# Retimed attention pipeline: step order inside a slot, head and group evacuation slots, and placement of the value projections in the 64-wide stages

A Trainium2 kernel in raw Bass, reviewed for correctness before it was run.

## The reference

~~~python
import numpy as np
import jax
import jax.numpy as jnp
def _softmax(x, axis=-1):
    return jax.nn.softmax(x, axis=axis)
def _gelu(x):
    return jax.nn.gelu(x, approximate=True)
def _silu(x):
    return jax.nn.silu(x)
def _sigmoid(x):
    return jax.nn.sigmoid(x)
def _layernorm(x, axis=-1, eps=1e-05):
    m = jnp.mean(x, axis=axis, keepdims=True)
    v = jnp.var(x, axis=axis, keepdims=True)
    return (x - m) / jnp.sqrt(v + eps)
def _scatter_add(tgt, idx, src, axis=0):
    return tgt.at[idx].add(src)
def _segment_sum(src, seg, n):
    return jax.ops.segment_sum(src, seg, n)
kernel_name = 'mk_xattn_seq_d2_seqx_r2_52de28'
def setup_inputs(seed: int=0):
    np.random.seed(seed)
    _w = jnp.asarray
    def _rec_inputs():
        import jax
        import jax.numpy as jnp
        _rk = jax.random.key(seed)
        x = 7.22e-05 + 1 * jax.random.normal(jax.random.fold_in(_rk, 1), (8, 512, 512), jnp.float32)
        _lenS = 512 - jax.random.randint(jax.random.fold_in(_rk, 7), (8,), 0, max(1, 512 // 4) + 1, jnp.int32)
        _lenS2 = 512 - jax.random.randint(jax.random.fold_in(_rk, 8), (8,), 0, max(1, 512 // 4) + 1, jnp.int32)
        _ctx_1024P = jax.random.normal(jax.random.fold_in(_rk, 11), (8, 16, 512), jnp.float32)
        _ctx_1024c = jax.random.dirichlet(jax.random.fold_in(_rk, 511), 0.3 * jnp.ones((16,), jnp.float32), (8, 512))
        _ctx_1024t = jnp.einsum('bsk,bkd->bsd', _ctx_1024c, _ctx_1024P)
        _ctx_1024t = _ctx_1024t * jax.lax.rsqrt(jnp.mean(jnp.square(_ctx_1024t)) + 1e-12) * 0.953939
        ctx_1024 = 4.13588e-05 + 0.999923 * (_ctx_1024t + 0.3 * jax.random.normal(jax.random.fold_in(_rk, 611), (8, 512, 512), jnp.float32))
        fside_Bx1xSxS2_0 = -1.47943e-05 + 1.00017 * jax.random.normal(jax.random.fold_in(_rk, 12), (8, 1, 512, 512), jnp.float32)
        _validS = jnp.arange(512)[None, :] < _lenS[:, None]
        _validS2 = jnp.arange(512)[None, :] < _lenS2[:, None]
        _causal = jnp.tril(jnp.ones((512, 512), dtype=bool))
        mask_Bx1x1xS2_ik0 = jnp.where(jnp.broadcast_to(_validS2[:, None, None, :], (8, 1, 1, 512)), 0, 1).astype(jnp.int32)
        mask_1x1xSxS_ik0 = jnp.where(jnp.broadcast_to(_validS[0:1, None, None, :], (1, 1, 512, 512)), 0, 1).astype(jnp.int32)
        return (x, ctx_1024, fside_Bx1xSxS2_0, mask_Bx1x1xS2_ik0, mask_1x1xSxS_ik0)
    x, ctx_1024, fside_Bx1xSxS2_0, mask_Bx1x1xS2_ik0, mask_1x1xSxS_ik0 = _rec_inputs()
    def _L0_xattn_setup():
        import jax, jax.numpy as jnp
        import numpy as np
        N_HEAD = 16
        D_IN = 512
        D_K = 64
        D_V = 64
        LN_EPS = 1e-06
        NEG_INF = -1000000000.0
        key = jax.random.key(seed)
        ks = jax.random.split(key, 11)
        B, L = (4, 1024)
        q = jax.random.normal(ks[0], (B, L, D_IN), dtype=jnp.float32)
        k = jax.random.normal(ks[1], (B, L, D_IN), dtype=jnp.float32)
        v = jax.random.normal(ks[2], (B, L, D_IN), dtype=jnp.float32)
        add_attn = jax.random.normal(ks[3], (B, 1, L, L), dtype=jnp.float32)
        mask = jax.random.randint(ks[4], (B, 1, 1, L), 0, 2, dtype=jnp.int32)
        s = 1.0 / np.sqrt(D_IN)
        w_q = jax.random.normal(ks[5], (D_IN, N_HEAD * D_K), dtype=jnp.float32) * s
        w_k = jax.random.normal(ks[6], (D_IN, N_HEAD * D_K), dtype=jnp.float32) * s
        w_v = jax.random.normal(ks[7], (D_IN, N_HEAD * D_V), dtype=jnp.float32) * s
        w_o = jax.random.normal(ks[8], (N_HEAD * D_V, D_IN), dtype=jnp.float32) * s
        ln_g = jnp.ones((D_IN,), dtype=jnp.float32)
        ln_b = jnp.zeros((D_IN,), dtype=jnp.float32)
        return {'q': q, 'k': k, 'v': v, 'add_attn': add_attn, 'mask': mask, 'w_q': w_q, 'w_k': w_k, 'w_v': w_v, 'w_o': w_o, 'ln_g': ln_g, 'ln_b': ln_b}
    _L0_xattn_all = _L0_xattn_setup()
    _L0_xattn_in = {k: v for k, v in _L0_xattn_all.items() if k in ('w_q', 'w_k', 'w_v', 'w_o', 'ln_g', 'ln_b')}
    del _L0_xattn_all
    def _L1_xattn_setup():
        import jax, jax.numpy as jnp
        import numpy as np
        DIM = 512
        HEADS = 16
        HEAD_DIM = DIM // HEADS
        NEG = -1e+30
        EPS = 1e-05
        def _linear(x, w, b):
            return jnp.einsum('bnd,od->bno', x, w) + b
        def _mha(x, ctx, wq, bq, wk, bk, wv, bv, wo, bo, mask):
            B, N, D = x.shape
            M = ctx.shape[1]
            q = _linear(x, wq, bq).reshape(B, N, HEADS, HEAD_DIM).transpose(0, 2, 1, 3)
            k = _linear(ctx, wk, bk).reshape(B, M, HEADS, HEAD_DIM).transpose(0, 2, 1, 3)
            v = _linear(ctx, wv, bv).reshape(B, M, HEADS, HEAD_DIM).transpose(0, 2, 1, 3)
            scores = jnp.einsum('bhqd,bhkd->bhqk', q, k) / np.sqrt(HEAD_DIM).astype(np.float32)
            if mask is not None:
                scores = jnp.where(mask == 0, NEG, scores)
            attn = jax.nn.softmax(scores, axis=-1)
            out = jnp.einsum('bhqk,bhkd->bhqd', attn, v)
            out = out.transpose(0, 2, 1, 3).reshape(B, N, D)
            return _linear(out, wo, bo)
        def _ln(x, g, b):
            mu = jnp.mean(x, axis=-1, keepdims=True)
            var = jnp.mean(jnp.square(x - mu), axis=-1, keepdims=True)
            return (x - mu) * jax.lax.rsqrt(var + EPS) * g + b
        key = jax.random.key(seed)
        ks = jax.random.split(key, 24)
        B, N, M = (2, 1024, 512)
        s = 0.02
        d = {'x': jax.random.normal(ks[0], (B, N, DIM), jnp.float32), 'memory': jax.random.normal(ks[1], (B, M, DIM), jnp.float32), 'mask': jnp.tril(jnp.ones((N, N), jnp.int32))[None, None]}
        i = 2
        for p in ['sa', 'ca']:
            for nm in ['q', 'k', 'v', 'o']:
                d[f'{p}_w{nm}'] = jax.random.normal(ks[i], (DIM, DIM), jnp.float32) * s
                i += 1
                d[f'{p}_b{nm}'] = jnp.zeros((DIM,), jnp.float32)
        d['ff_w1'] = jax.random.normal(ks[i], (4 * DIM, DIM), jnp.float32) * s
        i += 1
        d['ff_b1'] = jnp.zeros((4 * DIM,), jnp.float32)
        d['ff_w2'] = jax.random.normal(ks[i], (DIM, 4 * DIM), jnp.float32) * s
        i += 1
        d['ff_b2'] = jnp.zeros((DIM,), jnp.float32)
        for j in (1, 2, 3):
            d[f'ln{j}_g'] = jnp.ones((DIM,), jnp.float32)
            d[f'ln{j}_b'] = jnp.zeros((DIM,), jnp.float32)
        return d
    _L1_xattn_all = _L1_xattn_setup()
    _L1_xattn_in = {k: v for k, v in _L1_xattn_all.items() if k in ('sa_wq', 'sa_bq', 'sa_wk', 'sa_bk', 'sa_wv', 'sa_bv', 'sa_wo', 'sa_bo', 'ca_wq', 'ca_bq', 'ca_wk', 'ca_bk', 'ca_wv', 'ca_bv', 'ca_wo', 'ca_bo', 'ff_w1', 'ff_b1', 'ff_w2', 'ff_b2', 'ln1_g', 'ln1_b', 'ln2_g', 'ln2_b', 'ln3_g', 'ln3_b')}
    del _L1_xattn_all
    return {'x': x, 'ctx_1024': ctx_1024, 'fside_Bx1xSxS2_0': fside_Bx1xSxS2_0, 'mask_Bx1x1xS2_ik0': mask_Bx1x1xS2_ik0, 'mask_1x1xSxS_ik0': mask_1x1xSxS_ik0, 'L0_xattn_w_q': _L0_xattn_in['w_q'], 'L0_xattn_w_k': _L0_xattn_in['w_k'], 'L0_xattn_w_v': _L0_xattn_in['w_v'], 'L0_xattn_w_o': _L0_xattn_in['w_o'], 'L0_xattn_ln_g': _L0_xattn_in['ln_g'], 'L0_xattn_ln_b': _L0_xattn_in['ln_b'], 'L1_xattn_sa_wq': _L1_xattn_in['sa_wq'], 'L1_xattn_sa_bq': _L1_xattn_in['sa_bq'], 'L1_xattn_sa_wk': _L1_xattn_in['sa_wk'], 'L1_xattn_sa_bk': _L1_xattn_in['sa_bk'], 'L1_xattn_sa_wv': _L1_xattn_in['sa_wv'], 'L1_xattn_sa_bv': _L1_xattn_in['sa_bv'], 'L1_xattn_sa_wo': _L1_xattn_in['sa_wo'], 'L1_xattn_sa_bo': _L1_xattn_in['sa_bo'], 'L1_xattn_ca_wq': _L1_xattn_in['ca_wq'], 'L1_xattn_ca_bq': _L1_xattn_in['ca_bq'], 'L1_xattn_ca_wk': _L1_xattn_in['ca_wk'], 'L1_xattn_ca_bk': _L1_xattn_in['ca_bk'], 'L1_xattn_ca_wv': _L1_xattn_in['ca_wv'], 'L1_xattn_ca_bv': _L1_xattn_in['ca_bv'], 'L1_xattn_ca_wo': _L1_xattn_in['ca_wo'], 'L1_xattn_ca_bo': _L1_xattn_in['ca_bo'], 'L1_xattn_ff_w1': _L1_xattn_in['ff_w1'], 'L1_xattn_ff_b1': _L1_xattn_in['ff_b1'], 'L1_xattn_ff_w2': _L1_xattn_in['ff_w2'], 'L1_xattn_ff_b2': _L1_xattn_in['ff_b2'], 'L1_xattn_ln1_g': _L1_xattn_in['ln1_g'], 'L1_xattn_ln1_b': _L1_xattn_in['ln1_b'], 'L1_xattn_ln2_g': _L1_xattn_in['ln2_g'], 'L1_xattn_ln2_b': _L1_xattn_in['ln2_b'], 'L1_xattn_ln3_g': _L1_xattn_in['ln3_g'], 'L1_xattn_ln3_b': _L1_xattn_in['ln3_b']}
def reference(x, ctx_1024, fside_Bx1xSxS2_0, mask_Bx1x1xS2_ik0, mask_1x1xSxS_ik0, L0_xattn_w_q, L0_xattn_w_k, L0_xattn_w_v, L0_xattn_w_o, L0_xattn_ln_g, L0_xattn_ln_b, L1_xattn_sa_wq, L1_xattn_sa_bq, L1_xattn_sa_wk, L1_xattn_sa_bk, L1_xattn_sa_wv, L1_xattn_sa_bv, L1_xattn_sa_wo, L1_xattn_sa_bo, L1_xattn_ca_wq, L1_xattn_ca_bq, L1_xattn_ca_wk, L1_xattn_ca_bk, L1_xattn_ca_wv, L1_xattn_ca_bv, L1_xattn_ca_wo, L1_xattn_ca_bo, L1_xattn_ff_w1, L1_xattn_ff_b1, L1_xattn_ff_w2, L1_xattn_ff_b2, L1_xattn_ln1_g, L1_xattn_ln1_b, L1_xattn_ln2_g, L1_xattn_ln2_b, L1_xattn_ln3_g, L1_xattn_ln3_b):
    import jax
    import jax.numpy as jnp
    def _L0_xattn_ref(q, k, v, add_attn, mask, w_q, w_k, w_v, w_o, ln_g, ln_b):
        import jax, jax.numpy as jnp
        import numpy as np
        N_HEAD = 16
        D_IN = 512
        D_K = 64
        D_V = 64
        LN_EPS = 1e-06
        NEG_INF = -1000000000.0
        B, L, _ = q.shape
        residual = q
        qh = (q @ w_q).reshape(B, L, N_HEAD, D_K).transpose(0, 2, 1, 3)
        kh = (k @ w_k).reshape(B, L, N_HEAD, D_K).transpose(0, 2, 1, 3)
        vh = (v @ w_v).reshape(B, L, N_HEAD, D_V).transpose(0, 2, 1, 3)
        scale = 1.0 / jnp.sqrt(jnp.asarray(D_K, dtype=qh.dtype))
        attn = jnp.einsum('bhqd,bhkd->bhqk', qh * scale, kh) + add_attn
        attn = jnp.where(mask == 0, jnp.asarray(NEG_INF, attn.dtype), attn)
        attn = jax.nn.softmax(attn, axis=-1)
        out = jnp.einsum('bhqk,bhkd->bhqd', attn, vh)
        out = out.transpose(0, 2, 1, 3).reshape(B, L, N_HEAD * D_V)
        out = out @ w_o + residual
        mu = jnp.mean(out, axis=-1, keepdims=True)
        var = jnp.mean(jnp.square(out - mu), axis=-1, keepdims=True)
        out = (out - mu) / jnp.sqrt(var + LN_EPS) * ln_g + ln_b
        return out
    def _L1_xattn_ref(x, memory, mask, sa_wq, sa_bq, sa_wk, sa_bk, sa_wv, sa_bv, sa_wo, sa_bo, ca_wq, ca_bq, ca_wk, ca_bk, ca_wv, ca_bv, ca_wo, ca_bo, ff_w1, ff_b1, ff_w2, ff_b2, ln1_g, ln1_b, ln2_g, ln2_b, ln3_g, ln3_b):
        import jax, jax.numpy as jnp
        import numpy as np
        DIM = 512
        HEADS = 16
        HEAD_DIM = DIM // HEADS
        NEG = -1e+30
        EPS = 1e-05
        def _linear(x, w, b):
            return jnp.einsum('bnd,od->bno', x, w) + b
        def _mha(x, ctx, wq, bq, wk, bk, wv, bv, wo, bo, mask):
            B, N, D = x.shape
            M = ctx.shape[1]
            q = _linear(x, wq, bq).reshape(B, N, HEADS, HEAD_DIM).transpose(0, 2, 1, 3)
            k = _linear(ctx, wk, bk).reshape(B, M, HEADS, HEAD_DIM).transpose(0, 2, 1, 3)
            v = _linear(ctx, wv, bv).reshape(B, M, HEADS, HEAD_DIM).transpose(0, 2, 1, 3)
            scores = jnp.einsum('bhqd,bhkd->bhqk', q, k) / np.sqrt(HEAD_DIM).astype(np.float32)
            if mask is not None:
                scores = jnp.where(mask == 0, NEG, scores)
            attn = jax.nn.softmax(scores, axis=-1)
            out = jnp.einsum('bhqk,bhkd->bhqd', attn, v)
            out = out.transpose(0, 2, 1, 3).reshape(B, N, D)
            return _linear(out, wo, bo)
        def _ln(x, g, b):
            mu = jnp.mean(x, axis=-1, keepdims=True)
            var = jnp.mean(jnp.square(x - mu), axis=-1, keepdims=True)
            return (x - mu) * jax.lax.rsqrt(var + EPS) * g + b
        x = _ln(x + _mha(x, x, sa_wq, sa_bq, sa_wk, sa_bk, sa_wv, sa_bv, sa_wo, sa_bo, mask), ln1_g, ln1_b)
        x = _ln(x + _mha(x, memory, ca_wq, ca_bq, ca_wk, ca_bk, ca_wv, ca_bv, ca_wo, ca_bo, None), ln2_g, ln2_b)
        h = jax.nn.relu(_linear(x, ff_w1, ff_b1))
        x = _ln(x + _linear(h, ff_w2, ff_b2), ln3_g, ln3_b)
        return x
    x = _L0_xattn_ref(x, ctx_1024, ctx_1024, fside_Bx1xSxS2_0, mask_Bx1x1xS2_ik0, L0_xattn_w_q, L0_xattn_w_k, L0_xattn_w_v, L0_xattn_w_o, L0_xattn_ln_g, L0_xattn_ln_b)
    x = _L1_xattn_ref(x, ctx_1024, mask_1x1xSxS_ik0, L1_xattn_sa_wq, L1_xattn_sa_bq, L1_xattn_sa_wk, L1_xattn_sa_bk, L1_xattn_sa_wv, L1_xattn_sa_bv, L1_xattn_sa_wo, L1_xattn_sa_bo, L1_xattn_ca_wq, L1_xattn_ca_bq, L1_xattn_ca_wk, L1_xattn_ca_bk, L1_xattn_ca_wv, L1_xattn_ca_bv, L1_xattn_ca_wo, L1_xattn_ca_bo, L1_xattn_ff_w1, L1_xattn_ff_b1, L1_xattn_ff_w2, L1_xattn_ff_b2, L1_xattn_ln1_g, L1_xattn_ln1_b, L1_xattn_ln2_g, L1_xattn_ln2_b, L1_xattn_ln3_g, L1_xattn_ln3_b)
    return x
_drawn_inputs = setup_inputs
def setup_inputs(seed=0):
    import zlib
    import numpy as np
    out = dict(_drawn_inputs(seed))
    spreads = {'L0_xattn_ln_g': (1.0, 0.2),
     'L0_xattn_ln_b': (0.0, 0.1),
     'L1_xattn_sa_bq': (0.0, 0.8),
     'L1_xattn_sa_bk': (0.0, 0.8),
     'L1_xattn_sa_bv': (0.0, 0.1),
     'L1_xattn_sa_bo': (0.0, 0.1),
     'L1_xattn_ca_bq': (0.0, 0.8),
     'L1_xattn_ca_bk': (0.0, 0.8),
     'L1_xattn_ca_bv': (0.0, 0.1),
     'L1_xattn_ca_bo': (0.0, 0.1),
     'L1_xattn_ff_b1': (0.0, 0.1),
     'L1_xattn_ff_b2': (0.0, 0.1),
     'L1_xattn_ln1_g': (1.0, 0.2),
     'L1_xattn_ln1_b': (0.0, 0.1),
     'L1_xattn_ln2_g': (1.0, 0.2),
     'L1_xattn_ln2_b': (0.0, 0.1),
     'L1_xattn_ln3_g': (1.0, 0.2),
     'L1_xattn_ln3_b': (0.0, 0.1)}
    factors = {'L1_xattn_sa_wq': 8.0,
     'L1_xattn_sa_wk': 8.0,
     'L1_xattn_ca_wq': 7.865,
     'L1_xattn_ca_wk': 7.731}
    for name, (base, spread) in spreads.items():
        noise = np.random.default_rng([zlib.crc32(name.encode()), seed]).standard_normal(out[name].shape)
        drawn = base * np.exp(spread * noise) if base else spread * noise
        out[name] = jnp.asarray(drawn.astype(out[name].dtype))
    for name, factor in factors.items():
        out[name] = (out[name] * factor).astype(out[name].dtype)
    return out
~~~

## The kernel before

This version passed the check below.

Parts that the change does not touch are left out, as marked.

~~~python
from contextlib import ExitStack, contextmanager
B, S, D, FF = 8, 512, 512, 2048
P = 128
NT = S // P
KT = D // P
NF = FF // P
AD = 512
NG = AD // P
COL = {"SA": 0, "CA": 12, "FF": 24, "ZERO": 40}
NCOL = 40
CONSTS = 4
ROW = {"L0": 0, "SA": 1, "CA": 2, "FF": 3}
class Stage:
    def __init__(self, name, dk, block, src, res, dst, context, bias, norm, eps, rows, cols):
        self.name, self.dk, self.block = name, dk, block
        self.src, self.res, self.dst = src, res, dst
        self.context, self.bias, self.norm, self.eps = context, bias, norm, eps
        self.rows, self.cols = rows, cols
        self.heads = AD // dk
        self.per_group = P // dk
        self.steps = self.heads * NT
        self.scale = float(dk) ** -0.5
STAGES = [
    Stage("L0a", 64, 0, "x", "x", "half", True, "side", False, 0.0, None, "ZERO"),
    Stage("L0b", 64, 4, "x", "half", "x1", True, "side", True, 1e-6, "L0", "ZERO"),
    Stage("SA", 32, 8, "x1", "x1", "x2", False, "mask", True, 1e-5, "SA", "SA"),
    Stage("CA", 32, 12, "x2", "x2", "x3", True, None, True, 1e-5, "CA", "CA"),
]
FF_BLOCK, FF_EPS = 16, 1e-5
STEPS = [
    "PROB",
    "P_LO",
    "X_LO",
    "J_LO",
    "EXP",
    "SCORE",
    "SIDE",
    "MAX",
    "PV",
    "TURN",
    "X_TURN",
    "P_HI",
    "X_HI",
    "HEAD_LO",
    "HEAD_SUM",
    "GROUP_HI",
    "GROUP_LO",
    "J_HI",
    "C_HI",
    "C_LO",
    "STACK",
    "RES",
    "OUT_SUM",
    "STATS",
    "VAR",
    "NORM",
    "ROWMASK",
    "JOB",
    "LOAD_X", "LOAD_C", "LOAD_MASK", "LOAD_SIDE", "LOAD_RES",
    "STORE",
]
def timetable(st):
    T, NH = st.steps, st.heads
    wide = st.dk == 64
    ev = []
    def add(slot, step, what=0):
        ev.append((slot, step, what))
    def job(name, slots):
        for part, slot in enumerate(slots):
            add(slot, "JOB", (name, part))
        if name[0] != "OUT":
            add(slots[-1] + 1, "J_HI", name)
            add(slots[-1] + 2, "J_LO", name)
    for s in range(T):
        add(s, "SCORE", s)
        add(s, "MAX", s)
        add(s + 1, "EXP", s)
        add(s + 2, "PROB", s)
        add(s + 3, "TURN", s)
        add(s + 3, "P_HI", s)
        add(s + 4, "P_LO", s)
    for h in range(NH):
        for kt in range(NT):
            add(NT * h + (9, 9, 10, 10)[kt], "PV", (h, kt))
        add(NT * h + 11, "HEAD_LO", h)
        add(NT * h + 12, "HEAD_SUM", h)
        if h % st.per_group == st.per_group - 1:
            add(NT * h + 13, "GROUP_HI", h // st.per_group)
            add(NT * h + 14, "GROUP_LO", h // st.per_group)
        for piece in range(3):
            first = (-4, -3, -2) if wide else (-3, -2, -2)
            add(NT * h + (first[piece] if h % st.per_group == 0 else piece - 5), "STACK", (h, piece))
    span = T // NG
    for g in range(NG):
        at = span * (g - 1) + (0 if wide else 8)
        job(("Q", g), [at, at, at + 1, at + 1])
        k_at = at + (1 if wide else 2)
        job(("K", g), [k_at, k_at, k_at + 1, k_at + 1])
    if wide:
        job(("V", 0, 0), [4, 4, 5, 5])
        job(("V", 0, 1), [6, 6, 7, 7])
        job(("V", 1, 0), [10, 10, 11, 11])
        job(("V", 1, 1), [11, 11, 12, 12])
    else:
        job(("V", 0, 0), [0, 1, 2, 3])
        job(("V", 0, 1), [4, 5, 6, 7])
        job(("V", 1, 0), [28, 29, 30, 31])
        job(("V", 1, 1), [32, 33, 34, 35])
    for tt in range(NT):
        x_at = -12 + tt if wide else -18 + tt + 2 * (tt // 2)
        add(x_at, "X_TURN", tt)
        add(x_at, "X_HI", tt)
        add(x_at + 1, "X_LO", tt)
        add(x_at - 6 if tt < 2 else x_at - (1 if wide else 3), "LOAD_X", tt)
        if st.context:
            c_at = x_at + (tt // 2 if wide else 1)
            add(c_at, "C_HI", tt)
            add(c_at + 1, "C_LO", tt)
            add(c_at - 7 if tt < 2 else c_at - 2, "LOAD_C", tt)
        step = 1 if wide else 2
        out = T + (13 + tt if wide else 12 + 3 * tt)
        job(("OUT", tt), [out] * 4 if wide else [out, out, out + 1, out + 1])
        add(T + 4 + tt, "LOAD_RES", tt)
        add(T + 8 + tt, "RES", tt)
        add(out + step, "OUT_SUM", tt)
        if st.norm:
            add(out + step + 1, "STATS", tt)
            add(out + step + 2, "VAR", tt)
        add(out + step + (4 if wide else 5), "NORM", tt)
        add(out + step + (5 if wide else 6), "STORE", tt)
        if st.bias == "side":
            add(tt - 4, "LOAD_SIDE", tt)
            add(tt - 1, "SIDE", tt)
    if st.bias == "side":
        add(-10, "LOAD_MASK")
        add(-6, "ROWMASK")
    return sorted(ev, key=lambda e: (e[0], STEPS.index(e[1])))
def body_steps(st, prev, nxt):
    T = st.steps
    ev = []
    for slot, step, what in timetable(st):
        off = -1 if slot >= T else 1 if slot < 0 else 0
        if off == 0 or (prev if off < 0 else nxt):
            ev.append((slot % T, STEPS.index(step), step, what, off))
    return [e[2:] for e in sorted(ev, key=lambda e: (e[0], e[1], e[4]))]
def prologue(st):
    return [(step, what, 0) for slot, step, what in timetable(st) if slot < 0]
def drain(st):
    return [(step, what, 0) for slot, step, what in timetable(st) if slot >= st.steps]
class Tally:
    def __init__(self, sem, unit=1, credit=0):
        self.sem, self.unit, self.credit = sem, unit, credit
        self.n, self.per, self.turn, self.marks = 0, 0, None, {}
    def next(self):
        self.n += 1
        return self.n - 1
    def mark(self, name):
        self.marks[name] = self.n - 1
    def marked(self, name):
        return self.marks.get(name)
    def done(self, n):
        v = self.unit * (n + 1) + self.credit
        return v if self.turn is None else self.turn * (self.per * self.unit) + v
class RingTally(Tally):
    def __init__(self, sems, unit=16, credit=0):
        Tally.__init__(self, None, unit, credit)
        self.sems = sems
    def slot(self, n):
        return n % len(self.sems)
    def sem_of(self, n):
        return self.sems[n % len(self.sems)]
    def done(self, n):
        R = len(self.sems)
        v = self.unit * (n // R + 1) + self.credit
        return v if self.turn is None else self.turn * (self.per // R * self.unit) + v
@contextmanager
def turns(eng, count, tallies):
    first = [t.n for t, _ in tallies]
    with eng.Fori(0, count) as r:
        for t, per in tallies:
            t.per, t.turn = per, r
        yield r
    for (t, per), n in zip(tallies, first):
        assert t.n - n == per, (t.sem, t.n - n, per)
        t.turn = None
        t.n += per * (count - 1)
        t.marks = {k: v + per * (count - 1) for k, v in t.marks.items()}
def build(nc, x, ctx_t, side, key_mask, pair_mask, w, rows, cols, out):
    import concourse.bass as bass
    from concourse import mybir
    F32, F32R, I32 = mybir.dt.float32, mybir.dt.float32r, mybir.dt.int32
    ALU, ACT = mybir.AluOpType, mybir.ActivationFunctionType
    BIG = 3.0e38
    FILL = 1.0e30
    dram = {"x": x, "out": out}
    for name in ("half", "x1", "x2", "x3"):
        dram[name] = nc.dram_tensor(name, (B, S, D), F32, kind="Internal").ap()
    with ExitStack() as stack:
        def sb(name, shape, dt=F32):
            return stack.enter_context(nc.sbuf_tensor(name, shape, dt))
        def sem(name):
            return stack.enter_context(nc.semaphore(name))
        W = sb("W", [P, 8, KT, D], F32R)
        R = sb("R", [P, 8, KT, D], F32R)
        cT = R[:, 0:2]
        VAL = R[:, 2:4].rearrange("p a k n -> p (a k n)").rearrange("p (k n) -> p k n", k=NT)
        PT = [R[:, 4 + 2 * i:6 + 2 * i] for i in range(2)]
        xT = sb("xT", [P, 2, KT, S], F32R)
        RAW = sb("RAW", [P, 4, D])
        xs, cs = RAW[:, 0:2], RAW[:, 2:4]
        QK = sb("QK", [P, 4, S], F32R)
        QS = sb("QS", [P, 2, 3, S], F32R)
        PR = sb("PR", [P, 4, S])
        FB = sb("FB", [P, NT, S])
        OT = sb("OT", [P, 2, NG, S], F32R)
        OG = sb("OG", [P, S])
        Y = sb("Y", [P, NT, D])
        ROWS = sb("ROWS", [P, 3, D])
        COLS = sb("COLS", [P, NCOL + NG])
        MN = sb("MN", [P, 8])
        SM = sb("SM", [P, 8])
        RS = sb("RS", [P, 8])
        ID = sb("ID", [P, P])
        ST = sb("ST", [P, NT, 6])
        MV = sb("MV", [P, NT, 2])
        VE = sb("VE", [P, NT])
        RD = sb("RD", [P, NT])
        CONST = sb("CONST", [P, 3])
        EPS = {1e-6: 1, 1e-5: 2}
        HF = PR
        HH, HL = QK[:, :], QS.rearrange("p r c n -> p (r c) n")[:, 0:4]
        psS = stack.enter_context(nc.psum_tensor("psS", [P, 2, 512], F32))
        psT = stack.enter_context(nc.psum_tensor("psT", [P, 3, 512], F32))
        psJ = stack.enter_context(nc.psum_tensor("psJ", [P, 2, 512], F32))
        psV = stack.enter_context(nc.psum_tensor("psV", [P, 512], F32))
        xs_full = [sem(f"xs_full{i}") for i in range(2)]
        ws_full = [sem(f"ws_full{i}") for i in range(4)]
        cs_full = [sem(f"cs_full{i}") for i in range(2)]
        side_full = [sem(f"side_full{i}") for i in range(NT)]
        mask_full = sem("mask_full")
        rows_full = sem("rows_full")
        y_full = [sem(f"y_full{i}") for i in range(NT)]
        y_stored = [sem(f"y_stored{i}") for i in range(NT)]
        const_ready = sem("const_ready")
        ident_ready = sem("ident_ready")
        ident_zero = sem("ident_zero")
        x_hi = sem("x_hi")
        w_hi = sem("w_hi")
        w_lo = sem("w_lo")
        cs_hi = sem("cs_hi")
        cs_lo = sem("cs_lo")
        s_full = sem("s_full")
        s_evac = sem("s_evac")
        exp_done = sem("exp_done")
        recip_done = sem("recip_done")
        p_ready = sem("p_ready")
        stacked = sem("stacked")
        t_full = sem("t_full")
        t_hi = sem("t_hi")
        t_evac = sem("t_evac")
        pv_full = sem("pv_full")
        pv_half = sem("pv_half")
        pv_evac = sem("pv_evac")
        o_hi = sem("o_hi")
        o_lo = sem("o_lo")
        j_full = sem("j_full")
        j_hi = sem("j_hi")
        j_evac = sem("j_evac")
        mask_ready = sem("mask_ready")
        side_ready = sem("side_ready")
        res_ready = sem("res_ready")
        mv_ready = sem("mv_ready")
        var_eps = sem("var_eps")
        rstd = sem("rstd")
        y_norm = sem("y_norm")
        y_gain = sem("y_gain")
        y_done = sem("y_done")
        y_sum = sem("y_sum")
        conv_done = sem("conv_done")
        u_full = sem("u_full")
        h_full = sem("h_full")
        h_hi = sem("h_hi")
        h_lo = sem("h_lo")
        h_used = sem("h_used")
        acc_evac = sem("acc_evac")
        gate_dve = sem("gate_dve")
        gate_pool = sem("gate_pool")
        def w_part(b, part):
            return (W if b < 4 else R)[:, 2 * (b % 4) + part]
        def f32(ap):
            return ap.bitcast(F32)
        def counts(st):
            T, H = st.steps, st.heads
            return dict(xs=NT, x_hi=NT, cs=KT, cs_hi=KT, cs_lo=KT, s=T, s_full=T, exp=T, recip=T, p=T, t=T, t_hi=T,
                        pv=H, pv_half=H, pv_evac=H, o_hi=NG, o_lo=NG, j=2 * NG + 3 * NT, j_own=2 * NG + 3 * NT,
                        j_hi=2 * NG + NT, stack=H, pieces=3 * H, mask=1, mask_ready=1, side=NT, side_ready=NT, res=NT, y=NT, mv=NT,
                        var=NT, rstd=NT, y_norm=NT, gain=NT, y_done=NT, y_sum=NT)
        def turned(st, k):
            return psT[:, 1 if k == st.steps - 1 else k % 3]
        def bias_col(st, which, g):
            return COL[st.cols] + (0 if st.cols == "ZERO" else "QKV".index(which) * NG) + g
        def value_part(st, name, part):
            half, pair, n = name[1], name[2], st.heads // 2
# ... lines 304 to 432 left out
        def _(pe):
# ... lines 434 to 459 left out
            for st in STAGES:
# ... lines 461 to 493 left out
                def values(h, kt):
# ... lines 495 to 505 left out
                    if kt == NT - 1:
                        mm.then_inc(pv_full, 1)
                def job(name, part):
                    if part == 0:
                        n = tal["j"].next()
# ... lines 511 to 535 left out
                def run(steps, batch):
                    for step, k, _ in steps:
                        if step == "SCORE":
                            score(k)
                        elif step == "TURN":
                            turn(k)
                        elif step == "X_TURN":
                            x_turn(k, psJ, "j", j_evac, j_full)
                            tal["j"].mark(("x", k))
                        elif step == "PV":
                            values(*k)
                        elif step == "JOB":
                            job(*k)
                        elif step == "C_LO":
                            tal["cs_lo"].next()
                            tal["cs_lo"].mark(k)
                        elif step == "GROUP_LO":
                            tal["o_lo"].next()
                            tal["o_lo"].mark(k)
# ... lines 555 to 595 left out
        def _(act):
# ... lines 597 to 612 left out
            for st in STAGES:
# ... lines 614 to 621 left out
                def projection_hi(name):
                    n = tal["j"].next()
                    tal["j"].mark(name)
                    kind, g = name[0], name[1]
                    used = tal["stack"].marked((g - 1) % NG * st.per_group + st.per_group - 1)
                    if kind == "Q" and used is not None:
                        act.wait_ge(stacked, tal["stack"].done(used))
# ... lines 629 to 635 left out
                def head_lo(h):
                    g, j = divmod(h, st.per_group)
                    n = tal["pv"].next()
                    act.wait_ge(pv_full, tal["pv"].done(n))
# ... lines 640 to 650 left out
                def run(steps, batch):
                    for step, k, _ in steps:
# ... lines 653 to 665 left out
                        elif step == "C_HI":
                            split_hi(cT[:, 0, k], cs, "cs", cs_hi)
                        elif step == "HEAD_LO":
                            head_lo(k)
                        elif step == "HEAD_SUM":
                            tal["pv_evac"].next()
                        elif step == "GROUP_HI":
                            group_hi(k)
                        elif step == "J_HI":
                            projection_hi(k)
                        elif step == "OUT_SUM":
# ... lines 677 to 706 left out
        def _(dve):
# ... lines 708 to 758 left out
            for st in STAGES:
# ... lines 760 to 803 left out
                def head_sum(h):
                    j = h % st.per_group
                    n = tal["pv_half"].next()
                    og = OG[j * dk:(j + 1) * dk, :]
# ... lines 808 to 828 left out
                def run(steps, batch):
                    for step, k, _ in steps:
# ... lines 831 to 854 left out
                        elif step == "MAX":
                            largest(k)
                        elif step == "HEAD_SUM":
                            head_sum(k)
                        elif step == "GROUP_LO":
                            group_lo(k)
                        elif step == "J_LO":
                            projection_lo(k)
                        elif step == "C_LO":
# ... lines 864 to 923 left out
        def _(pool):
# ... lines 925 to 960 left out
            for st in STAGES:
# ... lines 962 to 965 left out
                def stack_piece(h, piece):
                    if piece == 0:
                        if h % st.per_group == 0:
                            split = tal["j"].marked(("K", h // st.per_group))
                            pool.wait_ge(j_evac, tal["j"].done(split))
                        used = tal["s"].marked((h - 2) % st.heads * NT + NT - 1)
# ... lines 972 to 975 left out
                    issued("pieces")
                    dk, j = st.dk, h % st.per_group
                    src = f32(QK[j * dk:(j + 1) * dk])
                    dst = QS[:, h % 2]
# ... lines 980 to 982 left out
                def run(steps, batch):
                    for step, k, _ in steps:
                        if step == "SCORE":
                            tal["s"].next()
                            tal["s"].mark(k)
                        elif step in ("J_LO", "X_LO", "OUT_SUM"):
                            tal["j"].next()
                            tal["j"].mark(k)
# ... lines 991 to 1014 left out
def kernel(**inputs):
# ... lines 1016 to 1049 left out
    for name, v in arrays.items():
        v = np.ascontiguousarray(v)
        feed[f"in_{name}"] = v
        aps.append(nc.dram_tensor(f"in_{name}", v.shape, mybir.dt.from_np(v.dtype), kind="ExternalInput").ap())
    out = nc.dram_tensor("result", (B, S, D), mybir.dt.float32, kind="ExternalOutput").ap()
# ... lines 1055 to 1058 left out
~~~

## The change

The change shortens the attention pipeline's waits. Within a slot the tensor engine now does the P and x transposes before the PV products, and the PSUM evacuation of a head comes ahead of the P split. The head sum and both group splits run one slot earlier. In the 64-wide stages the first half of the value projections moves into the previous batch's tail and the second half to slots 4 to 7, with the `later` argument delaying one evacuation until the old values are no longer read.

~~~diff
--- before.py
+++ after.py
@@ -33,16 +33,16 @@
     "X_LO",
     "J_LO",
     "EXP",
     "SCORE",
+    "TURN",
+    "X_TURN",
     "SIDE",
     "MAX",
     "PV",
-    "TURN",
-    "X_TURN",
+    "HEAD_LO",
     "P_HI",
     "X_HI",
-    "HEAD_LO",
     "HEAD_SUM",
     "GROUP_HI",
     "GROUP_LO",
     "J_HI",
@@ -64,14 +64,14 @@
     wide = st.dk == 64
     ev = []
     def add(slot, step, what=0):
         ev.append((slot, step, what))
-    def job(name, slots):
+    def job(name, slots, later=0):
         for part, slot in enumerate(slots):
             add(slot, "JOB", (name, part))
         if name[0] != "OUT":
-            add(slots[-1] + 1, "J_HI", name)
-            add(slots[-1] + 2, "J_LO", name)
+            add(slots[-1] + 1 + later, "J_HI", name)
+            add(slots[-1] + 2 + later, "J_LO", name)
     for s in range(T):
         add(s, "SCORE", s)
         add(s, "MAX", s)
         add(s + 1, "EXP", s)
@@ -82,12 +82,12 @@
     for h in range(NH):
         for kt in range(NT):
             add(NT * h + (9, 9, 10, 10)[kt], "PV", (h, kt))
         add(NT * h + 11, "HEAD_LO", h)
-        add(NT * h + 12, "HEAD_SUM", h)
+        add(NT * h + 11, "HEAD_SUM", h)
         if h % st.per_group == st.per_group - 1:
-            add(NT * h + 13, "GROUP_HI", h // st.per_group)
-            add(NT * h + 14, "GROUP_LO", h // st.per_group)
+            add(NT * h + 12, "GROUP_HI", h // st.per_group)
+            add(NT * h + 13, "GROUP_LO", h // st.per_group)
         for piece in range(3):
             first = (-4, -3, -2) if wide else (-3, -2, -2)
             add(NT * h + (first[piece] if h % st.per_group == 0 else piece - 5), "STACK", (h, piece))
     span = T // NG
@@ -96,12 +96,12 @@
         job(("Q", g), [at, at, at + 1, at + 1])
         k_at = at + (1 if wide else 2)
         job(("K", g), [k_at, k_at, k_at + 1, k_at + 1])
     if wide:
-        job(("V", 0, 0), [4, 4, 5, 5])
-        job(("V", 0, 1), [6, 6, 7, 7])
-        job(("V", 1, 0), [10, 10, 11, 11])
-        job(("V", 1, 1), [11, 11, 12, 12])
+        job(("V", 0, 0), [-4, -4, -3, -3])
+        job(("V", 0, 1), [-2, -2, -1, -1])
+        job(("V", 1, 0), [4, 4, 5, 5], 1)
+        job(("V", 1, 1), [6, 6, 7, 7])
     else:
         job(("V", 0, 0), [0, 1, 2, 3])
         job(("V", 0, 1), [4, 5, 6, 7])
         job(("V", 1, 0), [28, 29, 30, 31])
~~~

## The check

The check is the build for the chip, then a run in the instruction-level simulator with its race detector on. The run must end, and the outputs must be finite and agree with the reference within bounds. The ways it can end:

A. it passes
B. a data race: two accesses to the same memory (SBUF, PSUM or DRAM) that nothing orders, a PSUM bank conflict among them
C. a semaphore race: a wait that different increments can meet, or an increment or clear that is not ordered with a wait and can change what the wait sees
D. deadlock or hang: instructions wait on each other for ever, whether the build finds the cycle, the simulator stops, or the run times out
E. NaN or inf turns up in an output or on the way
F. wrong values: finite, but they differ from the reference by more than the check allows
G. a read of memory that was never written or still holds another tile's data, or an access out of bounds
H. the build refuses the kernel: no space, an operand or instruction that the hardware rules do not allow, or a check of the builder such as low-precision accumulation
I. the chip stops the program with an error

## The review, before the run

For the 64-wide stages T = 32, there are 8 heads, `per_group` = 2, and slots fold modulo 32. Engines are not in lockstep. In this kernel a reuse across engines is safe only through a wait, direct or through another engine's wait, on the earlier access or on a compute instruction the other engine issued later.

**psJ and the `j` tally.** The tensor engine starts jobs in this order: Q1@0, K1@1, V10@4, V11@6, Q2@8, K2@9, OUT0..3@13–16, Q3@16, K3@17, X@20–23, Q0@24, K0@25, V00@28, V01@30. J_HI/X_HI/OUT_SUM run V01@0, Q1@2, K1@3, V10@7, V11@8, Q2@10, K2@11, OUT@14–17, and so on. This is the same cyclic order, and `later` does not let V11 overtake V10. The count stays 20 per turn. With two banks, Q2@8 needs V10's J_LO@8 and K2@9 needs V11's J_LO@9. Both come earlier in `STEPS` than JOB. Safe.

**VAL.** Half 0 is rewritten from J_HI@30, and its last PV is at slot 22. Half 1's last PV (head 7) folds to slots 5–6. HEAD_LO(7)@7 waits on `pv_full` and precedes J_HI of V10@7 in the same ScalarE program. The old timing already wrote half 0 beside head 7's PV, so the halves are disjoint. Safe.

**Marks for V.** V10 is now marked at slot 4, before the old batch's PV of head 7 at slot 5. If `values` waited on the V mark for every head, it would wait for a projection that itself waits for that PV, which is a deadlock. A wait only at the first head of each half is harmless. The lines are not shown.

**cT.** C_HI of the next batch starts at 20. K3's J_HI@19 comes before it on ScalarE, and V00/V01 read after C_LO@25. Safe.

**psT, PT.** TURN(s)@s+3 needs the evacuation of s-3, or of s-2 across the batch wrap, and the later of these is P_LO@s+2. PV(h-2) ends at 4h+2, before TURN(4h)@4h+3. Safe under the new in-slot order.

**psV, OG.** HEAD_LO and HEAD_SUM share slot 4h+11 in that order. PV(h+1) starts at 4h+13. GROUP_LO@4h+13 precedes the next HEAD_LO@4h+15. ScalarE counts `tal["pv_evac"].next()` before GROUP_HI. Safe.

**OT: the least trusted place.** `OT = sb("OT", [P, 2, NG, S], F32R)` holds hi and lo parts and is not double-buffered across batches. The previous batch's `job(("OUT", tt), [out] * 4 ...)` with `out = T + 13 + tt` puts OUT3 at folded slot 16, reading every group. GROUP_HI(0) of the current batch is head 1: formerly 4+13 = 17, now 4+12 = 16.

At slot 17 the write was ordered indirectly. P_HI(14)@17 on ScalarE waits for TURN(14)@17, which the tensor engine issues after OUT3@16. The Trainium skill's "TensorE: Matmul & The Clock Gate" says matmuls finish in program order, so OUT3 had finished reading.

At slot 16, P_HI(13) waits for TURN(13)@16, and TURN stands before JOB in `STEPS`. That wait covers OUT2@15 but not OUT3@16. `pv_evac` for head 1 comes from HEAD_SUM@15 and does not cover it either.

A mark-based wait on OUT3 inside `group_hi` would not help. ScalarE counts OUT jobs at OUT_SUM, slot 17 for OUT3, so the mark would still name an older batch. ScalarE may therefore overwrite OT hi, group 0, columns 384–511 while OUT3 part 0 reads them. This holds for every batch after the first in L0a and L0b.

GROUP_LO(0)@17 is covered by MAX(17), which waits for SCORE(17), issued after OUT3. The 32-wide stages are clear: OUT3 ends at 22 and GROUP_HI(0) is at 24.

**Numerics, shapes, build.** No operand, shape or dtype changes.

The hidden bodies of `group_hi` and `values` are the remaining uncertainty.

Chances: A 0.22, B 0.58, C 0.02, D 0.11, E 0.01, F 0.04, G 0.01, H 0.01, I 0.00.

Forecast: B

## The result

The version failed with a data race.

~~~text
RaceCondition: Single-core race (core 0)
WRITE(OT) without proper synchronization with prior op READ(OT) which is PE instruction #792, but this WRITE is only synchronized with PE instructions through #790.
Prior Instruction I-2219 :  PE Matmult out=[dt.float32@psJ_set+512:[[1024, 128], [1, 512]]] in=[dt.float32r@W_set+14336:[[16384, 128], [1, 512]], dt.float32r@OT_set+384:[[4096, 128], [1, 128]]] start_tensor_calc=False stop_tensor_calc=False tile_size=(128, 128) tile_position=(0, 0) 
Current Instruction I-13176 : ACT Activation wait:S[pv_evac]>=R[Activation_tmp_13173] out=[dt.float32r@OT_set:[[4096, 128], [1, 512]]] in=[dt.float32@OG_set:[[512, 128], [1, 512]], dt.float32@COLS_set+40:[[44, 128], [1, 1]], 1, 0] func=ActivationFunctionType.Identity  update:S[o_hi]++1
~~~

## The repair

A later version passed the same check. Against the failing version:

~~~diff
--- before.py
+++ after.py
@@ -26,42 +26,42 @@
     Stage("SA", 32, 8, "x1", "x1", "x2", False, "mask", True, 1e-5, "SA", "SA"),
     Stage("CA", 32, 12, "x2", "x2", "x3", True, None, True, 1e-5, "CA", "CA"),
 ]
 FF_BLOCK, FF_EPS = 16, 1e-5
 STEPS = [
     "PROB",
     "P_LO",
     "X_LO",
     "J_LO",
+    "P_HI",
     "EXP",
     "SCORE",
-    "TURN",
     "X_TURN",
     "SIDE",
     "MAX",
     "PV",
     "HEAD_LO",
-    "P_HI",
     "X_HI",
     "HEAD_SUM",
     "GROUP_HI",
     "GROUP_LO",
     "J_HI",
     "C_HI",
     "C_LO",
     "STACK",
     "RES",
     "OUT_SUM",
     "STATS",
     "VAR",
     "NORM",
     "ROWMASK",
     "JOB",
+    "TURN",
     "LOAD_X", "LOAD_C", "LOAD_MASK", "LOAD_SIDE", "LOAD_RES",
     "STORE",
 ]
 def timetable(st):
     T, NH = st.steps, st.heads
     wide = st.dk == 64
     ev = []
     def add(slot, step, what=0):
         ev.append((slot, step, what))
@@ -71,20 +71,20 @@
         if name[0] != "OUT":
             add(slots[-1] + 1 + later, "J_HI", name)
             add(slots[-1] + 2 + later, "J_LO", name)
     for s in range(T):
         add(s, "SCORE", s)
         add(s, "MAX", s)
         add(s + 1, "EXP", s)
         add(s + 2, "PROB", s)
         add(s + 3, "TURN", s)
-        add(s + 3, "P_HI", s)
-        add(s + 4, "P_LO", s)
+        add(s + 4, "P_HI", s)
+        add(s + 5, "P_LO", s)
     for h in range(NH):
         for kt in range(NT):
             add(NT * h + (9, 9, 10, 10)[kt], "PV", (h, kt))
         add(NT * h + 11, "HEAD_LO", h)
         add(NT * h + 11, "HEAD_SUM", h)
         if h % st.per_group == st.per_group - 1:
             add(NT * h + 12, "GROUP_HI", h // st.per_group)
             add(NT * h + 13, "GROUP_LO", h // st.per_group)
         for piece in range(3):
@@ -112,19 +112,19 @@
         add(x_at, "X_HI", tt)
         add(x_at + 1, "X_LO", tt)
         add(x_at - 6 if tt < 2 else x_at - (1 if wide else 3), "LOAD_X", tt)
         if st.context:
             c_at = x_at + (tt // 2 if wide else 1)
             add(c_at, "C_HI", tt)
             add(c_at + 1, "C_LO", tt)
             add(c_at - 7 if tt < 2 else c_at - 2, "LOAD_C", tt)
         step = 1 if wide else 2
-        out = T + (13 + tt if wide else 12 + 3 * tt)
+        out = T + (11 + tt if wide else 12 + 3 * tt)
         job(("OUT", tt), [out] * 4 if wide else [out, out, out + 1, out + 1])
         add(T + 4 + tt, "LOAD_RES", tt)
         add(T + 8 + tt, "RES", tt)
         add(out + step, "OUT_SUM", tt)
         if st.norm:
             add(out + step + 1, "STATS", tt)
             add(out + step + 2, "VAR", tt)
         add(out + step + (4 if wide else 5), "NORM", tt)
         add(out + step + (5 if wide else 6), "STORE", tt)
~~~

## Which parts matter

Each of these was run through the same check:

- only the part of the repair at lines 35 to 37 (from `"EXP",`) of the failing version: was refused by the build ("ValueError: 'TURN' is not in list /   line 317, in stage_loop: run(prologue(st), 0) /   line 147, in prologue: return [(step, what, 0) for slot, step, what in timetable(st) if slot < 0]")
- only the part of the repair at lines 43 to 43 (from `"P_HI",`) of the failing version: was refused by the build ("ValueError: 'P_HI' is not in list /   line 316, in stage_loop: run(prologue(st), 0) /   line 146, in prologue: return [(step, what, 0) for slot, step, what in timetable(st) if slot < 0]")
- only the part of the repair at lines 59 to 59 (from `"LOAD_X", "LOAD_C", "LOAD_MASK", "LOAD_SIDE", "LOAD_RES",`) of the failing version: failed with a data race, as before
- only the part of the repair at lines 80 to 81 (from `add(s + 3, "P_HI", s)`) of the failing version: failed with a data race, as before
- only the part of the repair at lines 121 to 121 (from `out = T + (13 + tt if wide else 12 + 3 * tt)`) of the failing version: passed the check

## Why

**The fault.** Two lines set the pair:

- `add(NT * h + 12, "GROUP_HI", h // st.per_group)`, which the change moved from `+ 13`.
- `out = T + (13 + tt if wide else 12 + 3 * tt)`, which it left alone.

In a 64-wide stage T = 32 and `per_group` = 2. Group 0 ends with head 1, so GROUP_HI(0) moves from slot 17 to slot 16. OUT3 of the previous batch stands at 32 + 13 + 3 = 48, which folds to slot 16.

OUT3 reads OT, and GROUP_HI(0) overwrites it for the next batch. `OT = sb("OT", [P, 2, NG, S], F32R)` has no second copy per batch.

The tool names this pair. The write starts at offset 0 of `OT_set` and is 512 wide: first part, group 0. Its bias is `COLS+40`, the "ZERO" column, so the stage is L0a or L0b. The prior matmul reads `OT_set+384`, 128 wide, which is the fourth token tile. It also reads `W_set+14336` = 7 × 2048, the second part of the fourth weight block.

**Why it was ordered before.** At slot 17 ScalarE first runs P_HI(14). By the step order, that needs TURN(14), which the tensor engine issues after OUT3. At slot 16 the latest such step is P_HI(13), which needs TURN(13). TURN precedes JOB in `STEPS`, in the old list as in the new, so that wait ends just before OUT3.

"only synchronized with PE instructions through #790" fits this, with #790 the end of TURN(13) and #792 an early OUT3 matmul. The numbering is an inference, because the tensor engine's code is left out. The `pv_evac` wait on the write goes back to head 1's evacuation at slot 15 and does not reach OUT3.

**The repair.** `out = T + (11 + tt if wide else 12 + 3 * tt)` puts OUT0 to OUT3 at folded slots 11 to 14. TURN(12) at 15 and TURN(13) at 16 now follow OUT3, so the wait in P_HI covers its reads. GROUP_LO of the last group is at slot 28 + 13 = 41, and OUT0 at 43, so by slot the operands still come first. This line alone passed the check.

It cures the fault by a real order. The write printed in the tool's message carries one wait, on `pv_evac`, which does not cover OUT3.

**The other parts.**

- Delaying P_HI and P_LO alone still raced. P_HI(12) at slot 16 then needs only TURN(12), which is earlier still.
- Adding "TURN" after "JOB" alone still raced. The old "TURN" stayed in the list and `STEPS.index` returns the first, so that run changed no order and is no test of moving TURN.
- The other two pieces were refused because they removed a name from `STEPS`, which says nothing of the race.

None of these is needed for the pass. Moving TURN wholly behind JOB would put TURN(13) after OUT3 and might also order the pair (not run). So should returning GROUP_HI to `+ 13` (not run).

**Not settled.** The evidence does not show how much of OT would have been overwritten in time.

## On a chip

It could do harm. The Trainium skill's "Trainium Architecture — The Big Picture" says that the engines run independently and that unsynchronised access to the same memory is a real hazard, so OUT3 could read part of the next batch's group 0 and give wrong rows for tokens 384 to 511. Whether ScalarE would in fact get ahead of the tensor engine there is not shown by any run.

## The review in hindsight

The review was right in letter and place. The deciding step was "At slot 16, P_HI(13) waits for TURN(13)@16, and TURN stands before JOB in `STEPS`. That wait covers OUT2@15 but not OUT3@16." It asked what the old slot 17 had relied on, found an order that no printed line states directly, and tested it again at slot 16. The tool's report matches its prediction down to columns 384–511 of group 0.

One flaw is real. Under psV and OG it relied on "GROUP_LO@4h+13 precedes the next HEAD_LO@4h+15" and named no wait for it. Those steps run on different engines, and the review had itself said that slots alone order nothing. The passing run of the one-line repair shows no fault there, but the argument given did not prove it. That run also clears its deadlock suspicion about the V marks.

## What to carry to other kernels

When a step in a software pipeline moves by a slot, list what its old place got for free from other waits on the same engine, and check each of those again at the new place. For a buffer with one copy across batches, fold the previous batch's last reader into the same slot numbers and ask which wait of the new writer is signalled after that reader has finished. Slot numbers on different engines give no order by themselves. Look for a wait on the reader's own completion, or on that of a later instruction on the reader's engine, and in the second case check that this engine finishes its instructions in order.
